# A change to a kernel

A Trainium2 kernel in raw Bass. Each change is traced through the code before it is run; then its result is given, and at the end why.

## The inputs

From the reference program:

~~~python
kernel_name = 'mk_prb_d2_jaxref_r8_f5e472'
~~~

The reference program's inputs, by name, type and shape:

~~~text
L0_attn_x: float32 [4, 1024, 128]
L0_attn_w_ln_z: float32 [128, 128]
L0_attn_b_ln_z: float32 [128]
L0_attn_w_dt: float32 [128, 128]
L0_attn_b_dt: float32 [128]
L0_attn_w_y: float32 [128, 128]
L0_attn_b_y: float32 [128]
L0_attn_w_yact: float32 [128, 128]
L0_attn_b_yact: float32 [128]
L0_attn_h0: float32 [128]
L0_attn_w_fc: float32 [512, 128]
L0_attn_b_fc: float32 [512]
L0_attn_w_fcact: float32 [512, 128]
L0_attn_b_fcact: float32 [512]
L0_attn_w_out: float32 [128, 512]
L0_attn_b_out: float32 [128]
L0_attn_g_sio: float32 [128]
L0_attn_g_ffn: float32 [128]
L0_ffn_kernel: bfloat16 [128, 128]
L0_ffn_input_scale: float32 [1]
L0_ffn_kernel_scale: float32 [1]
L0_ffn_bias: bfloat16 [128]
L1_attn_wq: float32 [128, 128]
L1_attn_w_down: float32 [128, 64]
L1_attn_wk_up: float32 [64, 128]
L1_attn_wv_up: float32 [64, 128]
L1_attn_wo: float32 [128, 128]
L1_ffn_Wg: float32 [8, 128, 512]
L1_ffn_Wu: float32 [8, 128, 512]
L1_ffn_Wd: float32 [8, 512, 128]
~~~

## The kernel

This version passes the check below. Parts that the changes do not touch are left out, as marked.

~~~python
from contextlib import ExitStack
import numpy as np
import concourse.bass as bass
from concourse import mybir
F32 = mybir.dt.float32
F16 = mybir.dt.float16
BF16 = mybir.dt.bfloat16
U32 = mybir.dt.uint32
ALU = mybir.AluOpType
ACT = mybir.ActivationFunctionType
AX = mybir.AxisListType
P = 128
B, T = 4, 1024
NT = T // P
HT = NT // 2
HALF = T // 2
FF0 = 4
NE, FE = 8, 4
SLOTS = NE * FE * 2
LAT = 64
H, D = 16, 8
G = 4
NG = H // G
PAGE = 32
LN_EPS, RMS_EPS = 1e-5, 1e-6
SCALE = float(1.0 / np.sqrt(np.float32(D)))
FIXED_ROW, MASK_ROW, MAX_ROW = 3 * D, 32, 96
S_ROWS, ST_ROWS = 96, 98
BIG = 60000.0
W_Z, W_DT, W_Y, W_YACT, W_FC, W_FCACT, W_OUT, NW0 = 0, 1, 2, 3, 4, 8, 12, 16
(V_BZ, V_BDT, V_BY, V_BYACT, V_H0, V_GSIO, V_GFFN, V_BOUT, V_SIN, V_SK, V_BFC) = range(11)
V_BFCACT, NV_IN = V_BFC + FF0, V_BFC + 2 * FF0
V_NBDT, V_RIN, V_RK, V_SC, NV = (NV_IN + i for i in range(5))
STATS1, RSTD1, XR, XN, XB, AMAX, QUANT0 = 0, 1, 2, 4, 6, 6, 7
B_IN, SCAN, SCALES, H_LO = 9, 10, 10, 12
# ... lines 36 to 38 left out
USES = [(4, "xrT0 xrT1"), (5, "z0 z1"), (8, "dt0 dt1"), (9, "yact0 yact1"), (10, "qT0"), (11, "y80"), (13, "y0 y1"),
# ... lines 40 to 43 left out
PE_USES = {}
# ... lines 45 to 47 left out
S_USES = [[(0, 0, 128, 0), (2, 0, 384, 128)], [(1, 0, 256, 0), (5, 512, 256, 256)],
          [(4, 512, 128, 0), (6, 512, 384, 128)], [(3, 0, 512, 0)], [(4, 0, 512, 0)], [(5, 0, 512, 0)],
          [(6, 0, 512, 0)], [(7, 0, 512, 0)], [(7, 512, 512, 0)]]
NS = G * len(S_USES)
assert sum(S0_SLOTS.values()) == NS
SETS = [[0], [1, 7], [2, 6], [3, 5], [4]]
def columns(j):
    return T - P * j
PACKS = []
# ... lines 57 to 61 left out
        for _h in range(0, G, 2):
            PACKS.append((_p, _h // 2, [(_h, 4, 0), (_h + 1, 4, columns(4))]))
NPACK = len(PACKS)
WHERE = {(h, j): (place, col) for _, place, items in PACKS for h, j, col in items}
PIECES = [[(j, c) for j in js for c in range(2) if P * j < HALF * (c + 1)] for js in SETS]
PV_BEHIND = {4 * p + 5 + i: [(0, p, i)] for p in range(3) for i in range(len(PIECES[p]))}
PV_BEHIND[16], PV_BEHIND[17] = [(0, 3, 0)], [(0, 3, 1), (0, 3, 2)]
PV_BEHIND[0] = [(1, 4, 0)]
assert [len(pieces) for pieces in PIECES] == [2, 3, 3, 3, 1]
MAX0_SLOT = 62
S_TAIL = [2, 2, 2, 2]
S_BEFORE = 4
S_BEHIND0 = [2, 2, 2, 2, 2, 2, 2, 2, 2, 2, 2, 2, 2, 2, 0, 0, 0, 0]
S_BEHIND = [2]*16 + [0, 0]
OUT_BEHIND, MAX_BEHIND, PO_BEHIND, FIN_BEHIND = 4, 16, 1, 2
EARLY = 2
LAG = 4
UNITS = [2, 3, 4, 12, 13, 14, 15, 16] * 2 + [33, 34, 36, 37, 38, 39, 40, 41]
UNITS_BEHIND = {}
for _u, _slot in enumerate(sorted(UNITS)):
    UNITS_BEHIND.setdefault(_slot, []).append(_u)
assert S_BEFORE + sum(S_BEHIND) == NS and sum(S_TAIL) + sum(S_BEHIND0) == NS
FRONT = [use for s in sorted(PE_USES) for use in PE_USES[s]]
S0 = [("s", 0, u) for u in range(NS)]
MAX0 = [("s", 0, NS), ("s", 0, NS + 1)]
S1 = [("s", 1, u) for u in range(sum(S_TAIL))]
FIN = [("fin", 0), ("fin", 1)]
def s_uses(g, k):
    before, behind = (sum(S_TAIL), S_BEHIND0) if g == 0 else (S_BEFORE, S_BEHIND)
    first = before + sum(behind[:k])
    return range(0 if k == 0 and g > 0 else first, first + behind[k])
def attention_order(fin):
    order = []
    for g in range(NG):
# ... lines 96 to 105 left out
BEFORE = FRONT + S0 + MAX0 + S1 + attention_order(False)
CYCLE = FRONT + S0 + MAX0 + S1 + attention_order(True)
LAST = FIN
assert len(BEFORE) % 2 == 0 and len(CYCLE) % 2 == 0
READER = {"xrT": ("xrT_lo", 2), "z": ("sz_ready", 2), "dt": ("a_ready", 2), "yact": ("yact_ready", 2),
# ... lines 111 to 115 left out
def read_by(n, use):
    kind = use[0]
    if kind == "s":
        _, g, u = use
        if u >= NS:
            return "maxrow_ready", 2 * NG * n + 2 * g + u - NS + 1
        return "scores_read", NS * (NG * n + g) + u + 1
    if kind == "o":
        return "att_ready", 2 * NG * n + 2 * use[1] + use[2] + 1
    name, per = READER[kind]
    return name, per * n + use[1] + (2 if kind in ("q", "qs") else 0) + 1
def position(n, use):
    if use[0] == "fin":
        return (LAST if isinstance(n, int) and n == B - 1 else CYCLE), n
    if isinstance(n, int) and n == 0:
        return BEFORE, None
    return CYCLE, n - 1
FEATURE = np.array([D * (G * g + h) + d for g in range(NG) for d in range(D) for h in range(G)])
def rope_tables():
    inv = 1.0 / 10000.0 ** (np.arange(0, D, 2, dtype=np.float32) / D)
    ang = np.outer(np.arange(T, dtype=np.float32), inv)
    d = FEATURE % D
    sign = np.where(d % 2 == 0, np.float32(-1), np.float32(1))[:, None]
    cos, sin = (f(ang).astype(np.float32).T[d // 2] for f in (np.cos, np.sin))
    return np.ascontiguousarray(cos), np.ascontiguousarray(sin * sign)
def fixed_rows():
    page = np.arange(T) // PAGE
    rows = np.arange(T // PAGE)[:, None]
    q, k = (np.zeros((n - FIXED_ROW, T), np.float16) for n in (MAX_ROW, ST_ROWS))
    at = slice(MASK_ROW - FIXED_ROW, MASK_ROW - FIXED_ROW + T // PAGE)
    q[at] = np.where(page[None] == rows, BIG, 0.0)
    k[at] = np.where(page[None] > rows, -BIG, 0.0)
    k[MAX_ROW - FIXED_ROW:] = 1.0
    return q, k
def build(nc, x, vecs, w0_in, w1_in, w1u_in, wf_in, k8, bias8, c_ident, c_cos, c_sin, c_maskq, c_maskk, out):
    with ExitStack() as ctx:
        def sb(name, shape, dt=F32):
            return ctx.enter_context(nc.sbuf_tensor(name, shape, dt))
        def ps(name, shape, dt=F32):
            return ctx.enter_context(nc.psum_tensor(name, shape, dt))
        sem = {}
# ... lines 157 to 169 left out
        ).split():
            sem[name] = ctx.enter_context(nc.semaphore(name))
# ... lines 172 to 179 left out
        WQ, WQS, WDN, WO = slice(0, 128), slice(128, 256), slice(256, 320), slice(320, 448)
        WK, WKS, WV = slice(0, 128), slice(128, 256), slice(256, 384)
# ... lines 182 to 202 left out
        x_nat = sb("x_nat", [P, NT, P])
# ... lines 204 to 210 left out
        y8 = tmp[:, 0, 0:HT * P // 2].bitcast(BF16).rearrange("p (t d) -> p t d", d=P)
# ... lines 212 to 222 left out
        QO = [sb(f"qo{i}", [P, G, T], F16) for i in range(3)]
        KO = [sb(f"ko{i}", [P, G, T], F16) for i in range(3)]
# ... lines 225 to 238 left out
        y_out = x1
# ... lines 240 to 244 left out
        ring = [ps(f"ring{i}", [P, HALF]) for i in range(2)]
        ring16 = [r[:].bitcast(F16) for r in ring]
        HC = [slice(0, HALF), slice(HALF, T)]
        def tiles(c):
            return slice(HT * c, HT * c + HT)
        def index_and_before(n, use):
            order, cycle = position(n, use)
            i = order.index(use)
            before = i // 2
            if cycle is not None:
                before = before + len(BEFORE) // 2 + cycle * (len(CYCLE) // 2)
            return order, i, before
        def tail_uses(i):
            return range(sum(S_TAIL[:i]), sum(S_TAIL[:i + 1]))
        def filled(b, g):
            return (2 if g % 3 == 0 else 1) * b + g // 3 + 1
        def s0_uses(s):
            first = sum(m for t, m in S0_SLOTS.items() if t < s)
            return range(first, first + S0_SLOTS.get(s, 0))
        def bank(n, use):
            return index_and_before(n, use)[1] % 2
        def wait_full(eng, n, use):
            _, i, before = index_and_before(n, use)
            eng.wait_ge(ring_full[i % 2], before + 1)
        def wait_free(eng, n, use):
            order, i, _ = index_and_before(n, use)
            if order is BEFORE and i < 2:
                return
            if i >= 2:
                last = order[i - 2]
                m = n if order is LAST else n + (use[0] == "fin") - (last[0] == "fin")
            else:
                last = CYCLE[len(CYCLE) - 2 + i]
                m = n if use[0] == "fin" else n - 1
            name, value = read_by(m, last)
            eng.wait_ge(sem[name], value)
        block = ctx.enter_context(nc.Block())
        @block.sync
        def _(sp):
            def load_x(n):
                sp.dma_start(x_nat[:], x[bass.ds(n, 1)].rearrange("b (t p) d -> p (b t) d", p=P)
                             ).then_inc(sem["x_loaded"], 16)
# ... lines 287 to 297 left out
            def stage_unit(u):
                if u >= 4:
                    sp.wait_ge(sem["wf_lo"], u - 3)
                sp.dma_start(stage[u % 4], wf_in[:, u, :]).then_inc(w_staged[u % 4], 16)
# ... lines 302 to 308 left out
            def scatter(b, g, parts="kq"):
                i = g % 3
                rows = slice(D * G * g, D * G * (g + 1))
                for part in parts:
                    operand, rotated, order = (KO, kh, (0, 1, 0)) if part == "k" else (QO, qh, (0, 0, 1))
                    for at, which in enumerate(order):
                        sp.dma_start(operand[i][D * at:D * at + D, :, :], rotated[rows, which, :]).then_inc(qk_loaded[i], 16)
            def put_max(b, g):
                sp.wait_ge(sem["maxrow_ready"], 2 * NG * b + 2 * g + 2)
                for s in range(2):
                    sp.dma_start(QO[g % 3][MAX_ROW + s:MAX_ROW + s + 1, :, :], maxrow[:, s, :]).then_inc(max_loaded[g % 3], 16)
            def first_groups(n):
                for part in "kq":
                    for half in ("hi", "lo"):
                        sp.wait_ge(sem[f"{part}_{half}"], 2 * n + 2)
                    scatter(n, 0, part)
                for g in (1, 2):
                    scatter(n, g)
            def attention(b, fin):
                put_max(b, 0)
                if fin:
                    sp.wait_ge(sem["up_full"], SLOTS * b)
                for name in ("xT_hi", "xT_lo"):
                    sp.wait_ge(sem[name], 2 * b + 2)
                sp.dma_start(exT[:], xT[:]).then_inc(sem["handed_over"], 16)
                if fin:
                    store(b - 1)
                put_max(b, 1)
                sp.wait_ge(sem["st_full"], NPACK * (NG * b + 1))
                scatter(b, 3)
                put_max(b, 2)
                put_max(b, 3)
            def store(b):
                for c in range(2):
                    sp.wait_ge(sem["y_ready"], 2 * b + c + 1)
                    sp.dma_start(out[bass.ds(b, 1)].rearrange("b (t p) d -> p (b t) d", p=P)[:, tiles(c), :],
                                 y_out[:, tiles(c), :]).then_inc(sem["stored"], 16)
            first_groups(0)
            attention(0, False)
# ... lines 348 to 355 left out
        STEPS = 7
        @block.gpsimd
        def _(pool):
            nc.gpsimd.memset(ln_eps[:], LN_EPS)
            nc.gpsimd.memset(rms_eps[:], RMS_EPS)
            nc.gpsimd.memset(neg_half[:], -0.5).then_inc(sem["half_made"], 1)
            pool.wait_ge(sem["half_made"], 1)
            def weights(u):
                pool.wait_ge(sem["wf_hi"], u + 1)
                nc.gpsimd.tensor_tensor(wf[:, u, 1, :], stage[u % 4], wf[:, u, 0, :], ALU.subtract).then_inc(sem["wf_lo"], 1)
            def chain(n, first):
                count = [first]
                def link(ins):
                    ins.then_inc(sem["pool_steps"], 1)
                    count[0] += 1
                    pool.wait_ge(sem["pool_steps"], STEPS * n + count[0])
                return link
            MEAN, VAR = mv[:, :, 0], mv[:, :, 1]
            def rstd1(n):
                pool.wait_ge(sem["stats1"], n + 1)
                link = chain(n, 0)
                link(nc.gpsimd.tensor_tensor(st[:, 0, :], VAR, ln_eps[:], ALU.add))
                link(nc.gpsimd.tensor_tensor(st[:, 2, :], st[:, 0, :], rms_eps[:], ALU.mult))
                link(nc.gpsimd.tensor_tensor(st[:, 1, :], st[:, 2, :], VAR, ALU.add))
                nc.gpsimd.tensor_tensor(st[:, 3, :], st[:, 1, :], neg_half[:], ALU.pow).then_inc(sem["ln1_ready"], 1)
            def rstd2(n):
                pool.wait_ge(sem["stats2"], n + 1)
                link = chain(n, 3)
                link(nc.gpsimd.tensor_tensor(st[:, 0, :], MEAN, MEAN, ALU.mult))
                link(nc.gpsimd.tensor_tensor(st[:, 1, :], st[:, 0, :], VAR, ALU.add))
                link(nc.gpsimd.tensor_tensor(st[:, 0, :], st[:, 1, :], rms_eps[:], ALU.add))
                nc.gpsimd.tensor_tensor(st[:, 4, :], st[:, 0, :], neg_half[:], ALU.pow).then_inc(sem["r2_ready"], 1)
            def rstd3(n):
                pool.wait_ge(sem["stats3"], n + 1)
                link = chain(n, 6)
                link(nc.gpsimd.tensor_tensor(st[:, 0, :], VAR, ln_eps[:], ALU.add))
                nc.gpsimd.tensor_tensor(st[:, 5, :], st[:, 0, :], neg_half[:], ALU.pow).then_inc(sem["ln2_ready"], 1)
            def front(n, s):
                if s == RSTD1:
                    rstd1(n)
                if s == RSTD1 + 2:
                    nc.gpsimd.tensor_tensor(st[:, 2, :], st[:, 0, :], neg_half[:], ALU.pow).then_inc(sem["ln1_ready"], 1)
                if s == RSTD2:
                    rstd2(n)
                if s == RSTD3:
                    rstd3(n)
                for name, i in PE_USES.get(s - 1, ()):
                    if name in ("ks", "qs"):
                        hi, lo, dst = ("k_hi", "k_lo", kh) if name == "ks" else ("q_hi", "q_lo", qh)
                        pool.wait_ge(sem[hi], 2 * n + i + 1)
                        nc.gpsimd.tensor_tensor(dst[:, 1, HC[i]], misc[:, i, :], dst[:, 0, HC[i]], ALU.subtract
                                                ).then_inc(sem[lo], 1)
                    if name == "fc":
                        f, c = i // 2, i % 2
                        pool.wait_ge(sem["hid_hi"], 2 * FF0 * n + i + 1)
                        nc.gpsimd.tensor_tensor(hid[:, f, T + HALF * c:T + HALF * c + HALF], hid32[i % 2],
                                                hid[:, f, HALF * c:HALF * c + HALF], ALU.subtract).then_inc(sem["hid_lo"], 1)
            def expert_lo(b, s):
                pool.wait_ge(sem["e_hi"], SLOTS * b + s + 1)
                nc.gpsimd.tensor_tensor(e_lo[s % 5], h32[s % 3], e_hi[s % 5], ALU.subtract).then_inc(sem["e_lo"], 1)
            def experts(b, more):
                for s in range(SLOTS + 1):
                    if s:
                        expert_lo(b, s - 1)
                    if more and s < SLOTS:
                        front(b + 1, s)
# ... lines 422 to 429 left out
        def _(pe):
            def three(o, whi, wlo, xhi, xlo, start, stop, inc=None):
                nc.tensor.matmul(o, whi, xhi, start=start, stop=False)
                nc.tensor.matmul(o, whi, xlo, start=False, stop=False)
                mm = nc.tensor.matmul(o, wlo, xhi, start=False, stop=stop)
                if inc is not None:
                    mm.then_inc(inc, 1)
            def turn(n, use, src, idt, dst=None):
                wait_free(pe, n, use)
                i = bank(n, use)
                r = (dst or ring)[i]
                for t in range(HT):
                    mm = nc.tensor.transpose(r[:, P * t:P * t + P], src(HT * use[-1] + t), idt)
                mm.then_inc(ring_full[i], 1)
            def product(n, use, w, at, xs, c, rows=P, m=P):
                wait_free(pe, n, use)
                i = bank(n, use)
                three(ring[i][0:m, :], w[0:rows, 0, at], w[0:rows, 1, at], xs[0:rows, 0, HC[c]],
                      xs[0:rows, 1, HC[c]], True, True, ring_full[i])
            def w0block(at):
                return w0[:, :, at, :]
# ... lines 451 to 530 left out
            def maxima(b, g):
                pe.wait_ge(sem["max_steps"], 3 * (NG * b + g + 1))
                for s in range(2):
                    use = ("s", g, NS + s)
                    wait_free(pe, b, use)
                    i = bank(b, use)
                    nc.tensor.transpose(ring16[i][0:G * NT, 0:P], mhl[:, s, :], ident16[:]).then_inc(ring_full[i], 1)
            def front(n, s):
                for use in PE_USES.get(s, ()):
                    front_use(n, use)
            def first_scores(n, s, i):
                for u in s0_uses(s)[i:i + 1]:
                    scores(n, 0, u)
            def first_maxima(n, s):
                if s == MAX0_SLOT:
                    maxima(n, 0)
# ... lines 547 to 582 left out
            def output(b, g):
                for c in range(2):
                    pe.wait_ge(sem["po_ready"], 2 * (NG * b + g) + c + 1)
                    turn(b, ("o", g, c), lambda t: po[:, P * t:P * t + P], ident[:])
            def finish(b):
                for c in range(2):
                    pe.wait_ge(sem["fT_ready"], 2 * b + c + 1)
                    turn(b, ("fin", c), lambda t: fT[:, P * t:P * t + P], ident[:])
            def attention(b, fin):
                for g in range(NG):
                    for k in range(NPACK):
                        pieces = [(g - back, p, i) for back, p, i in PV_BEHIND.get(k, ()) if g >= back]
                        uses = list(s_uses(g, k)) if g + 1 < NG else []
                        if k == 0 and g > 0:
                            for u in uses[:S_BEFORE]:
                                scores(b, g + 1, u)
                            uses = uses[S_BEFORE:]
                        for step in range(max(len(uses), 1 + len(pieces))):
                            if step < len(uses):
                                scores(b, g + 1, uses[step])
                            if step == 0:
                                pack(b, g, k)
                            elif step <= len(pieces):
                                times_v(b, *pieces[step - 1])
                        if k == OUT_BEHIND and g > 0:
                            output(b, g - 1)
                        if k == FIN_BEHIND and g == 0 and fin:
                            finish(b - 1)
                        if k == MAX_BEHIND and g + 1 < NG:
                            maxima(b, g + 1)
                times_v(b, NG - 1, len(SETS) - 1, 0)
                gate_up(b, 0)
                output(b, NG - 1)
                gate_up(b, 1)
                pe.wait_ge(sem["att_ready"], 2 * NG * (b + 1))
                for c in range(2):
                    turn(b, ("attT", c), lambda t: att[:, t, :], ident[:])
                for c in range(2):
                    pe.wait_ge(sem["attT_lo"], 2 * b + c + 1)
                    three(acc[c][:], w1[:, 0, WO], w1[:, 1, WO], attT[:, 0, HC[c]], attT[:, 1, HC[c]], True, False)
                    for t in range(HT):
                        nc.tensor.matmul(acc[c][:, P * t:P * t + P], x2[:, HT * c + t, :], ident[:], start=False, stop=False)
            def unit(s):
                return s // (2 * FE), s // 2 % FE, s % 2
# ... lines 627 to 641 left out
            def down(b, s):
                e, f, c = unit(s)
                pe.wait_ge(sem["e_lo"], SLOTS * b + s + 1)
                ws = slice(P * f, P * f + P)
                three(acc[c][:], wf[:, 3 * e + 2, 0, ws], wf[:, 3 * e + 2, 1, ws], e_hi[s % 5], e_lo[s % 5],
                      False, s >= SLOTS - 2, sem["down_done"])
            def experts(b, more):
                for s in range(SLOTS + LAG):
                    if s < SLOTS:
                        if s >= EARLY:
                            gate_up(b, s, b + 1 if more else None)
                        if more:
                            front(b + 1, s)
                            first_scores(b + 1, s, 1)
                    if s >= LAG:
                        down(b, s - LAG)
                    if more and s < SLOTS:
                        first_scores(b + 1, s, 2)
                        first_maxima(b + 1, s)
                    if more and s >= SLOTS:
                        for u in tail_uses(s - SLOTS):
                            scores(b + 1, 1, u)
# ... lines 664 to 681 left out
        def _(act):
            act.wait_ge(sem["w0_loaded"], 2 * 16)
            for i in range(2):
                nc.scalar.activation(w0[:, 0, 8 * i:8 * i + 8, :].rearrange("p a b -> p (a b)"), w0nat[:, T * i:T * i + T],
                                     ACT.Copy).then_inc(sem["w0_hi"], 1)
            act.wait_ge(sem["w1_loaded"], 2 * 16)
            nc.scalar.activation(w1[:, 0, :], w1nat, ACT.Copy).then_inc(sem["w1_hi"], 1)
            nc.scalar.activation(w1u[:, 0, :], w1unat, ACT.Copy).then_inc(sem["w1_hi"], 1)
            act.wait_ge(sem["vec_loaded"], 16)
            act.wait_ge(sem["vec_steps"], 1)
            def vcol(i):
                return vec[:, i:i + 1]
            def hi_of(n, use, dst, name, scale=1.0, rows=P):
                wait_full(act, n, use)
                nc.scalar.activation(dst[0:rows, 0, HC[use[1]]], ring[bank(n, use)][0:rows, :], ACT.Copy,
                                     scale=scale).then_inc(sem[name], 1)
            def front_use(n, use):
# ... lines 699 to 702 left out
                elif name == "z":
                    if isinstance(n, int) and c == 0:
                        act.wait_ge(sem["w0_lo"], 2)
                    wait_full(act, n, use)
                    nc.scalar.activation(sz[:, HC[c]], r[:], ACT.Sigmoid, bias=vcol(V_BZ)).then_inc(sem["sz_ready"], 1)
                elif name == "dt":
                    wait_full(act, n, use)
                    nc.scalar.activation(sdt[:, HC[c]], r[:], ACT.Sigmoid, bias=vcol(V_BDT)).then_inc(sem["sdt_ready"], 1)
                    nc.scalar.activation(a_dec[:, HC[c]], r[:], ACT.Sigmoid, scale=-1.0,
                                         bias=vcol(V_NBDT)).then_inc(sem["a_ready"], 1)
                elif name == "yact":
                    wait_full(act, n, use)
                    nc.scalar.activation(sy[:, HC[c]], r[:], ACT.Silu, bias=vcol(V_BYACT)).then_inc(sem["yact_ready"], 1)
                elif name == "qT":
                    wait_full(act, n, use)
                    nc.scalar.activation(qT[:, HC[c]], ring16[bank(n, use)][:, 0:HALF], ACT.Copy).then_inc(sem["qT_ready"], 1)
                elif name == "xr2T":
                    hi_of(n, use, xrT, "xr2T_hi", vcol(V_GFFN))
                elif name == "fcact":
                    if c >= 2:
                        act.wait_ge(sem["hid_ready"], 2 * FF0 * n + c - 1)
                    wait_full(act, n, use)
                    nc.scalar.activation(gated[:, c % 2, :], r[:], ACT.Silu,
                                         bias=vcol(V_BFCACT + c // 2)).then_inc(sem["fcact_ready"], 1)
                elif name == "out":
                    wait_full(act, n, use)
                    nc.scalar.activation(oT[:, HC[c]], r[:], ACT.Identity, bias=vcol(V_BOUT)).then_inc(sem["oT_ready"], 1)
                elif name == "xT":
# ... lines 731 to 733 left out
                elif name == "v":
                    wait_full(act, n, use)
                    nc.scalar.activation(v1[:, tiles(c), :, 0:D], r[:].rearrange("p (t h d) -> p t h d", t=HT, h=H),
                                         ACT.Copy).then_inc(sem["v_ready"], 1)
            def front_hi(n, use):
                name, c = use
                if name == "fc":
                    act.wait_ge(sem["hid_ready"], 2 * FF0 * n + c + 1)
                    nc.scalar.activation(hid[:, c // 2, HALF * (c % 2):HALF * (c % 2) + HALF], hid32[c % 2],
                                         ACT.Copy).then_inc(sem["hid_hi"], 1)
                elif name in ("ks", "qs"):
                    which, dst = ("k_hi", kh) if name == "ks" else ("q_hi", qh)
                    act.wait_ge(sem["rot_ready"], 4 * n + (0 if name == "ks" else 2) + c + 1)
                    nc.scalar.activation(dst[:, 0, HC[c]], misc[:, c, :], ACT.Copy).then_inc(sem[which], 1)
            def front(n, s):
                for use in PE_USES.get(s, ()):
                    front_use(n, use)
                for use in PE_USES.get(s - 1, ()):
                    front_hi(n, use)
                if s == SCAN + 1:
                    act.wait_ge(sem["h_ready"], n + 1)
                    nc.scalar.activation(h_hl[:, 0, :], hT, ACT.Copy).then_inc(sem["h_hi"], 1)
            def weights(u):
                act.wait_ge(w_staged[u % 4], 16 * (u // 4 + 1))
                nc.scalar.activation(wf[:, u, 0, :], stage[u % 4], ACT.Copy).then_inc(sem["wf_hi"], 1)
            def copy_out(b, g):
                act.wait_ge(sem["pv_done"], len(SETS) * (NG * b + g + 1))
                for c in range(2):
                    nc.scalar.activation(po[:, HC[c]], acc[c][:], ACT.Copy).then_inc(sem["po_ready"], 1)
            def finish(b):
                for c in range(2):
                    act.wait_ge(sem["down_done"], SLOTS * b + SLOTS - 1 + c)
                    nc.scalar.activation(fT[:, HC[c]], acc[c][:], ACT.Copy).then_inc(sem["fT_ready"], 1)
            def attention(b, fin):
                if fin:
                    finish(b - 1)
                for g in range(NG):
                    for k in range(NPACK):
                        p, place, items = PACKS[k]
                        n = sum(columns(j) for _, j, _ in items)
                        buf = (len(SETS) * g + p) % 2
                        if place == 0 and (g > 0 or p >= 2):
                            act.wait_ge(sem["pv_done"], len(SETS) * (NG * b + g) + p - 1)
                        act.wait_ge(sem["st_full"], NPACK * (NG * b + g) + k + 1)
                        nc.scalar.activation(probs[:, buf, place, 0:n], pair[k % 2][:, 0:n], ACT.Exp,
                                             scale=SCALE).then_inc(sem["exp_done"], 1)
                        if k == PO_BEHIND and g > 0:
                            copy_out(b, g - 1)
                copy_out(b, NG - 1)
                expert_silu(b, 0)
                for c in range(2):
                    use = ("attT", c)
                    wait_full(act, b, use)
                    nc.scalar.activation(attT[:, 0, HC[c]], ring[bank(b, use)][:], ACT.Copy).then_inc(sem["attT_hi"], 1)
            def expert_silu(b, s):
                if s >= 2:
                    act.wait_ge(sem["h32_ready"], SLOTS * b + s - 1)
                act.wait_ge(sem["gate_full"], SLOTS * b + s + 1)
                nc.scalar.activation(sg[:, s % 2, :], pair[0][:, HC[s % 2]], ACT.Silu).then_inc(sem["silu_ready"], 1)
            def expert_hi(b, s):
                if s >= 5:
                    act.wait_ge(sem["down_done"], SLOTS * b + s - 4)
                act.wait_ge(sem["h32_ready"], SLOTS * b + s + 1)
                nc.scalar.activation(e_hi[s % 5], h32[s % 3], ACT.Copy).then_inc(sem["e_hi"], 1)
            def experts(b, more):
                for s in range(SLOTS + 1):
                    if 1 <= s < SLOTS:
                        expert_silu(b, s)
                    if s:
                        expert_hi(b, s - 1)
                    if more and s < SLOTS:
                        front(b + 1, s)
            for s in range(SLOTS):
                front(0, s)
                for u in UNITS_BEHIND.get(s, ()):
                    weights(u)
            attention(0, False)
            with act.Fori(0, B - 1) as b:
                experts(b, True)
                attention(b + 1, True)
            experts(B - 1, False)
            finish(B - 1)
        @block.vector
        def _(dve):
            def col(i):
                return vec[:, i:i + 1]
            nc.vector.memset(v1[:, :, :, D:D + 1], 1.0).then_inc(sem["v_ones"], 1)
            for z in acc:
                ins = nc.vector.memset(z[:], 0.0)
            ins.then_inc(sem["outs_made"], 1)
            dve.wait_ge(sem["vec_loaded"], 16)
            dve.wait_ge(sem["ident_loaded"], 16)
            nc.vector.tensor_copy(ident16[:], ident[:])
            nc.vector.tensor_scalar(col(V_NBDT), col(V_BDT), -1.0, None, ALU.mult)
            nc.vector.reciprocal(col(V_RIN), col(V_SIN))
            nc.vector.reciprocal(col(V_RK), col(V_SK))
            nc.vector.tensor_tensor(col(V_SC), col(V_SIN), col(V_SK), ALU.mult).then_inc(sem["vec_steps"], 1)
            dve.wait_ge(sem["vec_steps"], 1)
            def quantise(dst, src, rcp, shape, step, parts=(0, 1)):
                v, m = (tmp[:, i, 0:shape[0] * shape[1]] for i in range(2))
                v3 = v.rearrange("p (a b) -> p a b", b=shape[1])
                m3 = m.rearrange("p (a b) -> p a b", b=shape[1])
                if 0 in parts:
                    step(nc.vector.tensor_scalar(v3, src, rcp, None, ALU.mult))
                    step(nc.vector.tensor_scalar(m.bitcast(U32), v.bitcast(U32), 0x7F800000, None, ALU.bitwise_and))
                    step(nc.vector.tensor_scalar(m, m, 2.0 ** -6, 1.5 * 2.0 ** 20, ALU.max, ALU.mult))
                if 1 in parts:
                    step(nc.vector.tensor_tensor(v, v, m, ALU.add))
                    return nc.vector.tensor_tensor(dst, v3, m3, ALU.subtract)
            def weights_lo():
                for i in range(2):
                    dve.wait_ge(sem["w0_hi"], i + 1)
                    nc.vector.tensor_tensor(w0[:, 1, 8 * i:8 * i + 8, :].rearrange("p a b -> p (a b)"),
                                            w0nat[:, T * i:T * i + T],
                                            w0[:, 0, 8 * i:8 * i + 8, :].rearrange("p a b -> p (a b)"),
                                            ALU.subtract).then_inc(sem["w0_lo"], 1)
                dve.wait_ge(sem["w1_hi"], 2)
                nc.vector.tensor_tensor(w1[:, 1, :], w1nat, w1[:, 0, :], ALU.subtract).then_inc(sem["w1_lo"], 1)
                nc.vector.tensor_tensor(w1u[:, 1, :], w1unat, w1u[:, 0, :], ALU.subtract).then_inc(sem["w1_lo"], 1)
            def quantise_kernel():
                count = [1]
                def link(ins):
                    ins.then_inc(sem["vec_steps"], 1)
                    count[0] += 1
                    dve.wait_ge(sem["vec_steps"], count[0])
# ... lines 859 to 864 left out
                link(quantise(k8q[:].rearrange("p (a b) -> p a b", a=1), k8b[:].rearrange("p (a b) -> p a b", a=1),
                              col(V_RK), (1, P), link))
                nc.vector.tensor_tensor(k8q[:], k8q[:], big, ALU.add).then_inc(sem["kq_ready"], 1)
                dve.wait_ge(sem["kq_ready"], 1)
            def lo_of(n, use, dst, hi, name, scale=1.0, rows=P):
                c = use[1]
                dve.wait_ge(sem[hi], 2 * n + c + 1)
                nc.vector.scalar_tensor_tensor(dst[0:rows, 1, HC[c]], ring[bank(n, use)][0:rows, :], scale,
                                               dst[0:rows, 0, HC[c]], ALU.mult, ALU.subtract).then_inc(sem[name], 1)
            def row_stats(src, half):
                for t in range(HT * half, HT * half + HT):
                    ins = nc.vector.bn_stats(raw6[:, t, :], src[:, t, :])
                return ins
            def aggregate(rows, name, n):
                dve.wait_ge(sem[rows], n + 1)
                dve.sem_inc(sem["rows_counted"], 1)
                for t in range(NT):
                    ins = nc.vector.bn_aggr(mv[:, t, :], raw6[:, t, :])
                ins.then_inc(sem[name], 1)
            QSTEPS = 8
            def centred(dst, src, scale_row, half):
                for t in range(HT * half, HT * half + HT):
                    ins = nc.vector.tensor_scalar(dst[:, t, :], src[:, t, :], mv[:, t, 0:1], st[:, scale_row, t:t + 1],
                                                  ALU.subtract, ALU.mult)
                return ins
            def quantise_half(n, half, part):
                k = [4 * half + 3 * part]
                def step(ins):
                    ins.then_inc(sem["quant_steps"], 1)
                    k[0] += 1
                    dve.wait_ge(sem["quant_steps"], QSTEPS * n + k[0])
                last = quantise(qb[:, tiles(half), :], xb[:, tiles(half), :], col(V_RIN), (HT, P), step, (part,))
                if part:
                    last.then_inc(sem["q_ready"], 1)
            def scale_of_tokens(n):
                dve.wait_ge(sem["amax_ready"], n + 1)
                nc.vector.tensor_scalar(amax[:], amax[:], col(V_RIN), 464.0, ALU.mult, ALU.is_gt).then_inc(sem["sc_ready"], 1)
                dve.wait_ge(sem["sc_ready"], 3 * n + 1)
                nc.vector.tensor_scalar(amax[:], amax[:], 3e38, 3e38, ALU.mult, ALU.mult).then_inc(sem["sc_ready"], 1)
                dve.wait_ge(sem["sc_ready"], 3 * n + 2)
                nc.vector.tensor_scalar(sc_tok[:], amax[:], 0.0, col(V_SC), ALU.mult, ALU.add).then_inc(sem["sc_ready"], 1)
            def front_use(n, use):
                name, c = use
                r = ring[bank(n, use)]
                r3 = r[:].rearrange("p (t d) -> p t d", d=P)
                if name == "xrT":
                    lo_of(n, use, xrT, "xrT_hi", "xrT_lo", col(V_GSIO))
                elif name == "y8":
                    wait_full(dve, n, use)
                    dve.wait_ge(sem["sc_ready"], 3 * n + 3)
                    if c == 1:
                        dve.wait_ge(sem["x_y8_ready"], 2 * n + 1)
                    for t in range(HT):
                        ins = nc.vector.tensor_scalar(y8[:, t, :], r[:, P * t:P * t + P],
                                                      sc_tok[:, HT * c + t:HT * c + t + 1], None, ALU.mult)
                    ins.then_inc(sem["y8_read"], 1)
                    dve.wait_ge(sem["y8_read"], 2 * n + c + 1)
                    nc.vector.tensor_tensor(y8, y8, bias_bc[:].rearrange("p (o d) -> p o d", o=1).to_broadcast([P, HT, P]),
                                            ALU.add).then_inc(sem["y8_ready"], 1)
                    dve.wait_ge(sem["y8_ready"], 2 * n + c + 1)
                    nc.vector.tensor_tensor(x_nat[:, tiles(c), :], x_nat[:, tiles(c), :], y8, ALU.add
                                            ).then_inc(sem["x_y8_ready"], 1)
                elif name == "y":
                    wait_full(dve, n, use)
                    dve.wait_ge(sem["yact_ready"], 2 * n + c + 1)
                    nc.vector.scalar_tensor_tensor(yT[:, HC[c]], r[:], col(V_BY), sy[:, HC[c]],
                                                   ALU.add, ALU.mult).then_inc(sem["yT_ready"], 1)
                elif name == "ynat":
                    wait_full(dve, n, use)
                    nc.vector.tensor_tensor(x1[:, tiles(c), :], r3, xn[:, tiles(c), :], ALU.add).then_inc(sem["x1_ready"], 1)
                elif name == "xr2T":
                    lo_of(n, use, xrT, "xr2T_hi", "xr2T_lo", col(V_GFFN))
                elif name == "fc":
                    if c >= 2:
                        dve.wait_ge(sem["hid_lo"], 2 * FF0 * n + c - 1)
                    dve.wait_ge(sem["fcact_ready"], 2 * FF0 * n + c + 1)
                    wait_full(dve, n, use)
                    nc.vector.scalar_tensor_tensor(hid32[c % 2], r[:], col(V_BFC + c // 2), gated[:, c % 2, :],
                                                   ALU.add, ALU.mult).then_inc(sem["hid_ready"], 1)
                elif name == "onat":
                    wait_full(dve, n, use)
                    nc.vector.tensor_tensor(x2[:, tiles(c), :], r3, x1[:, tiles(c), :], ALU.add).then_inc(sem["onat_read"], 1)
                    dve.wait_ge(sem["onat_read"], 2 * n + c + 1)
                    dve.wait_ge(sem["x_y8_ready"], 2 * n + c + 1)
                    nc.vector.tensor_tensor(x2[:, tiles(c), :], x2[:, tiles(c), :], x_nat[:, tiles(c), :],
                                            ALU.add).then_inc(sem["x2_ready"], 1)
                elif name == "xT":
                    lo_of(n, use, xT, "xT_hi", "xT_lo")
# ... lines 953 to 960 left out
                elif name in ("ks", "qs"):
# ... lines 962 to 967 left out
                    dve.wait_ge(sem["rope2"], j + 1)
                    nc.vector.tensor_tensor(misc[:, c, :], tmp[:, 0, :], tmp[:, 1, :], ALU.add).then_inc(sem["rot_ready"], 1)
            def half_of(s, first):
                return s - first if s in (first, first + 1) else None
            def front(n, s):
                if s == STATS1:
                    dve.wait_ge(sem["x_loaded"], 16 * n + 16)
                    row_stats(x_nat, 0)
                    row_stats(x_nat, 1).then_inc(sem["rows1"], 1)
                if s == RSTD1:
                    aggregate("rows1", "stats1", n)
                if (half := half_of(s, XR)) is not None:
                    dve.wait_ge(sem["ln1_ready"], 2 * n + 1)
                    centred(xr, x_nat, 3, half).then_inc(sem["xr_ready"], 1)
                if s == H_LO:
                    dve.wait_ge(sem["h_hi"], n + 1)
# ... lines 984 to 988 left out
                if s == SCAN:
                    dve.wait_ge(sem["b_ready"], 2 * n + 2)
                    dve.wait_ge(sem["a_ready"], 2 * n + 2)
                    nc.vector.tensor_tensor_scan(hT, a_dec, sz, col(V_H0), ALU.mult, ALU.add).then_inc(sem["h_ready"], 1)
                if (half := half_of(s, XR2)) is not None:
                    dve.wait_ge(sem["r2_ready"], n + 1)
# ... lines 995 to 1002 left out
                if (half := half_of(s, XN)) is not None:
                    dve.wait_ge(sem["ln1_ready"], 2 * n + 2)
                    centred(xn, x_nat, 2, half).then_inc(sem["xn_ready"], 1)
                if s == XB:
                    dve.wait_ge(sem["xn_ready"], 2 * n + 2)
# ... lines 1008 to 1022 left out
                if (part := half_of(s, QUANT1)) is not None:
                    dve.wait_ge(sem["x_y8_ready"], 2 * n + 1)
                    quantise_half(n, 1, part)
                if (half := half_of(s, STATS3)) is not None:
# ... lines 1027 to 1032 left out
            def first_scores(n, s, places):
                for u in s0_uses(s)[places]:
                    scores(n, 0, u)
                    if u == NS - 1:
                        maxima_steps(n, 0)
                if s == MAX0_SLOT and places.stop is None:
                    maxima_rows(n, 0)
# ... lines 1040 to 1055 left out
            def maxima_steps(b, g):
                m = mx[g % 2]
                done = 3 * (NG * b + g)
                dve.wait_ge(sem["scores_read"], NS * (NG * b + g + 1))
                nc.vector.tensor_tensor(m[:, :, 4:8], m[:, :, 4:8], m[:, :, 8:12], ALU.max).then_inc(sem["max_steps"], 1)
                dve.wait_ge(sem["max_steps"], done + 1)
                parts = [mhl[:, s, :].rearrange("p (h i) -> p h i", h=G) for s in range(2)]
                nc.vector.tensor_scalar(parts[0], m[:, :, 0:8], -1.0, None, ALU.mult).then_inc(sem["max_steps"], 1)
                dve.wait_ge(sem["max_steps"], done + 2)
                nc.vector.scalar_tensor_tensor(parts[1], m[:, :, 0:8], -1.0, parts[0], ALU.mult, ALU.subtract
                                               ).then_inc(sem["max_steps"], 1)
            def maxima_rows(b, g):
                for s in range(2):
                    use = ("s", g, NS + s)
                    wait_full(dve, b, use)
                    if s == 0 and not (isinstance(b, int) and b == 0 and g == 0):
                        before = (g - 1) % NG
                        dve.wait_ge(max_loaded[before % 3], 32 * (filled(b, before) if g else 2 * b))
                    nc.vector.tensor_copy(maxrow[:, s, :], ring16[bank(b, use)][0:G * NT, 0:P]).then_inc(sem["maxrow_ready"], 1)
            def output(b, g):
                if g == 0 and not isinstance(b, int):
                    dve.wait_ge(sem["stored"], 32 * b)
                for c in range(2):
                    use = ("o", g, c)
                    no = 2 * (NG * b + g) + c
                    r = ring[bank(b, use)][:].rearrange("p (t h r) -> p t h r", t=HT, h=G)
                    wait_full(dve, b, use)
                    nc.vector.reciprocal(rden[:, c], r[:, :, :, D]).then_inc(sem["rden_ready"], 1)
                    dve.wait_ge(sem["rden_ready"], no + 1)
                    nc.vector.tensor_tensor(att[:, tiles(c), 32 * g:32 * g + 32].rearrange("p t (h d) -> p t h d", h=G),
                                            r[:, :, :, 0:D],
                                            rden[:, c].rearrange("p t (h o) -> p t h o", o=1).to_broadcast([P, HT, G, D]),
                                            ALU.mult).then_inc(sem["att_ready"], 1)
            def finish(b):
                for c in range(2):
                    use = ("fin", c)
                    wait_full(dve, b, use)
                    nc.vector.tensor_copy(y_out[:, tiles(c), :], ring[bank(b, use)][:].rearrange("p (t d) -> p t d", d=P)
                                          ).then_inc(sem["y_ready"], 1)
            def attention(b, fin):
                for g in range(NG):
                    for k in range(NPACK):
                        if g + 1 < NG:
                            for u in s_uses(g, k):
                                scores(b, g + 1, u)
                                if u == NS - 1:
                                    maxima_steps(b, g + 1)
                        if k == OUT_BEHIND and g > 0:
                            output(b, g - 1)
                        if k == FIN_BEHIND and g == 0 and fin:
                            finish(b - 1)
                    if g + 1 < NG:
                        maxima_rows(b, g + 1)
                output(b, NG - 1)
                for c in range(2):
                    dve.wait_ge(sem["attT_hi"], 2 * b + c + 1)
                    nc.vector.tensor_tensor(attT[:, 1, HC[c]], ring[bank(b, ("attT", c))][:], attT[:, 0, HC[c]], ALU.subtract
                                            ).then_inc(sem["attT_lo"], 1)
            def expert_gated(b, s):
                if s >= 3:
                    dve.wait_ge(sem["e_lo"], SLOTS * b + s - 2)
                dve.wait_ge(sem["silu_ready"], SLOTS * b + s + 1)
                dve.wait_ge(sem["up_full"], SLOTS * b + s + 1)
                nc.vector.tensor_tensor(h32[s % 3], pair[1][:, HC[s % 2]], sg[:, s % 2, :], ALU.mult).then_inc(sem["h32_ready"], 1)
            def experts(b, more):
                for s in range(SLOTS):
                    if more:
                        first_scores(b + 1, s, slice(0, 1))
                    expert_gated(b, s)
                    if more:
                        front(b + 1, s)
                        first_scores(b + 1, s, slice(1, None))
                if more:
                    for u in range(sum(S_TAIL)):
                        scores(b + 1, 1, u)
            for s in range(SLOTS):
                front(0, s)
                first_scores(0, s, slice(0, None))
                if s == 1:
                    weights_lo()
                if s == 3:
                    quantise_kernel()
            for u in range(sum(S_TAIL)):
                scores(0, 1, u)
            attention(0, False)
            with dve.Fori(0, B - 1) as b:
                experts(b, True)
                attention(b + 1, True)
            experts(B - 1, False)
            finish(B - 1)
def stacked(blocks):
    return np.ascontiguousarray(np.concatenate(blocks, axis=1))
def kernel(**inputs):
    import concourse.bacc as bacc
    from concourse.bass_utils import run_bass_kernel_spmd
    nc = bacc.Bacc("TRN2", target_bir_lowering=False, num_devices=1)
    a = {name: np.asarray(v) for name, v in inputs.items()}
    cos, sin = rope_tables()
    maskq, maskk = fixed_rows()
    def att0(name):
        return a[f"L0_attn_{name}"]
    def spread(v):
        return np.broadcast_to(v, (P,))
    vectors = [att0(n) for n in ("b_ln_z", "b_dt", "b_y", "b_yact", "h0", "g_sio", "g_ffn", "b_out")]
    vectors += [spread(a["L0_ffn_input_scale"]), spread(a["L0_ffn_kernel_scale"])]
    vectors += list(att0("b_fc").reshape(FF0, P)) + list(att0("b_fcact").reshape(FF0, P))
    w0 = [att0(n).T for n in ("w_ln_z", "w_dt", "w_y", "w_yact")]
    w0 += [att0(n)[P * f:P * f + P].T for n in ("w_fc", "w_fcact") for f in range(FF0)]
    w0 += [att0("w_out")[:, P * f:P * f + P].T for f in range(FF0)]
    partner = FEATURE ^ 1
    wq, wk = a["L1_attn_wq"], a["L1_attn_wk_up"]
    experts = np.stack([a["L1_ffn_Wg"], a["L1_ffn_Wu"],
                        a["L1_ffn_Wd"].reshape(NE, FE, P, P).transpose(0, 2, 1, 3).reshape(NE, P, FE * P)], axis=1)
    arrays = {
        "x": a["L0_attn_x"], "vecs": np.stack(vectors, axis=1), "w0_in": stacked(w0),
        "w1_in": stacked([wq[:, FEATURE], wq[:, partner], a["L1_attn_w_down"], a["L1_attn_wo"]]),
        "w1u_in": stacked([wk[:, FEATURE], wk[:, partner], a["L1_attn_wv_up"]]),
        "wf_in": experts.reshape(3 * NE, P, FE * P).transpose(1, 0, 2),
        "k8": a["L0_ffn_kernel"], "bias8": a["L0_ffn_bias"],
        "c_ident": np.eye(P, dtype=np.float32), "c_cos": cos, "c_sin": sin, "c_maskq": maskq, "c_maskk": maskk}
    arrays = {name: np.ascontiguousarray(v) for name, v in arrays.items()}
    args = [nc.dram_tensor(n, v.shape, mybir.dt.from_np(v.dtype), kind="ExternalInput").ap() for n, v in arrays.items()]
    y = nc.dram_tensor("y", (B, T, P), F32, kind="ExternalOutput").ap()
    build(nc, *args, y)
    r = run_bass_kernel_spmd(nc, [arrays], core_ids=[0])
    return r.results[0]["y"]
~~~

## The check

Each version is built for the chip and then run in the instruction-level simulator with its race detector on. The run must end, and the outputs must be finite and agree with the reference within bounds. A version can fail by a data race, a semaphore race, a deadlock, NaN or inf, wrong values, a read of memory that it has not written, or a refusal by the build. The simulator fills memory that was never written with NaN and refuses most reads of bytes that still belong to an earlier tile.

## Change 1, to the kernel above

~~~diff
--- before.py
+++ after.py
@@ -400,6 +400,10 @@
                 if s == RSTD3:
                     rstd3(n)
                 for name, i in PE_USES.get(s - 1, ()):
+                    if name == "y8":
+                        pool.wait_ge(sem["y8_ready"], 2 * n + i + 1)
+                        nc.gpsimd.tensor_tensor(x_nat[:, tiles(i), :], x_nat[:, tiles(i), :], y8, ALU.add
+                                                ).then_inc(sem["x_y8_ready"], 1)
                     if name in ("ks", "qs"):
                         hi, lo, dst = ("k_hi", "k_lo", kh) if name == "ks" else ("q_hi", "q_lo", qh)
                         pool.wait_ge(sem[hi], 2 * n + i + 1)
@@ -760,6 +764,12 @@
                 act.wait_ge(sem["pv_done"], len(SETS) * (NG * b + g + 1))
                 for c in range(2):
                     nc.scalar.activation(po[:, HC[c]], acc[c][:], ACT.Copy).then_inc(sem["po_ready"], 1)
+            def result(b):
+                for c in range(2):
+                    use = ("fin", c)
+                    wait_full(act, b, use)
+                    nc.scalar.activation(y_out[:, tiles(c), :], ring[bank(b, use)][:].rearrange("p (t d) -> p t d", d=P),
+                                         ACT.Copy).then_inc(sem["y_ready"], 1)
             def finish(b):
                 for c in range(2):
                     act.wait_ge(sem["down_done"], SLOTS * b + SLOTS - 1 + c)
@@ -779,6 +789,8 @@
                                              scale=SCALE).then_inc(sem["exp_done"], 1)
                         if k == PO_BEHIND and g > 0:
                             copy_out(b, g - 1)
+                        if k == FIN_BEHIND and g == 0 and fin:
+                            result(b - 1)
                 copy_out(b, NG - 1)
                 expert_silu(b, 0)
                 for c in range(2):
@@ -813,6 +825,7 @@
                 attention(b + 1, True)
             experts(B - 1, False)
             finish(B - 1)
+            result(B - 1)
         @block.vector
         def _(dve):
             def col(i):
@@ -921,9 +934,6 @@
                     dve.wait_ge(sem["y8_read"], 2 * n + c + 1)
                     nc.vector.tensor_tensor(y8, y8, bias_bc[:].rearrange("p (o d) -> p o d", o=1).to_broadcast([P, HT, P]),
                                             ALU.add).then_inc(sem["y8_ready"], 1)
-                    dve.wait_ge(sem["y8_ready"], 2 * n + c + 1)
-                    nc.vector.tensor_tensor(x_nat[:, tiles(c), :], x_nat[:, tiles(c), :], y8, ALU.add
-                                            ).then_inc(sem["x_y8_ready"], 1)
                 elif name == "y":
                     wait_full(dve, n, use)
                     dve.wait_ge(sem["yact_ready"], 2 * n + c + 1)
@@ -1086,12 +1096,6 @@
                                             r[:, :, :, 0:D],
                                             rden[:, c].rearrange("p t (h o) -> p t h o", o=1).to_broadcast([P, HT, G, D]),
                                             ALU.mult).then_inc(sem["att_ready"], 1)
-            def finish(b):
-                for c in range(2):
-                    use = ("fin", c)
-                    wait_full(dve, b, use)
-                    nc.vector.tensor_copy(y_out[:, tiles(c), :], ring[bank(b, use)][:].rearrange("p (t d) -> p t d", d=P)
-                                          ).then_inc(sem["y_ready"], 1)
             def attention(b, fin):
                 for g in range(NG):
                     for k in range(NPACK):
@@ -1102,8 +1106,6 @@
                                     maxima_steps(b, g + 1)
                         if k == OUT_BEHIND and g > 0:
                             output(b, g - 1)
-                        if k == FIN_BEHIND and g == 0 and fin:
-                            finish(b - 1)
                     if g + 1 < NG:
                         maxima_rows(b, g + 1)
                 output(b, NG - 1)
@@ -1142,7 +1144,6 @@
                 experts(b, True)
                 attention(b + 1, True)
             experts(B - 1, False)
-            finish(B - 1)
 def stacked(blocks):
     return np.ascontiguousarray(np.concatenate(blocks, axis=1))
 def kernel(**inputs):
~~~

### Trace

1. The hunks in order.
- Pool `front`: new branch for `y8`. It waits `y8_ready`, adds `y8` (bf16 view of `tmp[:, 0]`) into `x_nat[:, tiles(i), :]`, and increments `x_y8_ready`.
- ACT: new `result(b)`. It waits for the ring on `("fin", c)`, copies a PSUM ring bank into `y_out` (the same tensor as `x1`), and increments `y_ready`.
- ACT `attention`: `result(b - 1)` at g = 0, k = `FIN_BEHIND` = 2, if `fin`.
- ACT tail: `result(B - 1)` after `finish(B - 1)`.
- DVE `front_use`: the wait on `y8_ready` and the add into `x_nat` are removed.
- DVE: `finish` and its two calls are removed.

2. Legality of the Pool add. Operands are `x_nat` (fp32), `y8` (bf16) and output `x_nat`, each [128, 4, 128], all in SBUF and starting at partition 0. No PSUM operand appears. Each core works on its own 16 partitions, input and output alike, so the Trainium skill's GPSIMD warning about consecutive Pool instructions reading another core's partitions does not bite. Closed.

3. Who writes `y8` before Pool reads it? DVE writes it from PSUM, waits `y8_read`, adds the bias and posts `ALU.add).then_inc(sem["y8_ready"], 1)`. Pool waits `2 * n + i + 1`: 1 and 2 for n = 0, 3 and 4 for n = 1, 7 and 8 for n = 3. The counts match one increment per half. Closed by that wait.

4. Is anything on DVE still reading the old `x_nat` when Pool writes? `row_stats` reads it at slot 0, `centred(xr, ...)` at 2 and 3, `centred(xn, ...)` at 4 and 5. `y80` is at slot 11. VectorE is a strict FIFO, and the `y8_ready` increment comes from a later DVE instruction. `xn` has also been waited for (`xn_ready` 2n+2) at XB. Closed.

5. Can DVE overwrite `y8`'s bytes while Pool reads them? For half 0 the next `tmp` writers are QUANT1 and `y81`. QUANT1 begins with `dve.wait_ge(sem["x_y8_ready"], 2 * n + 1)`, and `y8` with c = 1 has the same wait. Both now wait for Pool's increment.
For half 1 the next printed `tmp` writer is the rope, whose projections need `xT`, which comes from `x2`. `onat` waits `dve.wait_ge(sem["x_y8_ready"], 2 * n + c + 1)`, that is 2n+2 for c = 1, before `x2_ready` rises. At the next input, the first quantise follows all of this on the DVE queue. Closed by the onat wait.

6. Readers of the summed `x_nat`: `onat` waits for half c before adding it. For n = 1 the values are 3 and 4. Pool posts them in the order i = 0, 1, and only Pool now increments `x_y8_ready`. The guard of `load_x` is left out. The last read of `x_nat` is still `onat` on DVE, and that read follows the Pool write, so any guard covering that read covers the write too.

7. Could Pool and DVE wait on each other? Pool adds half 0 in slot 12, because `PE_USES.get(s - 1, ())` reaches `y80` of slot 11. Before that it does `expert_lo(b, 11)`, which waits `e_hi` from ACT iteration 12 (`expert_silu(b, 12)`, then `expert_hi(b, 11)`). Those need `h32_ready` for s = 11, posted by DVE's `expert_gated(b, 11)` ahead of its slot 11 front, and PE's gate/up for 12, two stages after one whose `h32` is done. Neither needs DVE's later QUANT1.
The printed schedule has `qT0` at 10, `y80` at 11, `y0 y1` at 13, so `qT1` cannot block ACT before slot 12. Pool reaches its add and DVE's QUANT1 goes on. Parts of `gate_up` and `front` are left out; no printed line gives a cycle.

8. The first input: Pool's unit loop is partly left out. Units fall at slots 2, 3, 4, 12 and later, two each at 2, 3, 4. Before slot 12 Pool has six units, each fed by ACT (`wf_hi`) and staging. Staging waits only on earlier `wf_lo`, so no wait there points at `x_y8_ready`. The steps counter is also safe: the new add does not increment `pool_steps`, so `STEPS` = 7 (3 + 3 + 1) holds.

9. Legality of the ACT copy: PSUM fp32 input of 512 columns seen as [128, 4, 128], SBUF fp32 output, `ACT.Copy`. ScalarE reads PSUM and writes SBUF. `Copy` is among the functions the Trainium skill's ScalarE page calls filler in every table set. Closed.

10. Ring counts for `fin`. `wait_full(act, b, use)` computes the same value as the DVE version did, since the helper depends only on n and use. In the loop, `result(b - 1)` gets n = 0, 1, 2 with cycle = n. The tail has n = 3: order `LAST`, positions 0 and 1, before = `len(BEFORE) // 2 + 3 * (len(CYCLE) // 2)`. Ring banks are refilled only after `wait_free`; the `fin` entry of READER is left out, but `y_ready` is still the one counter posted after this read, with the same values 2b+1 and 2b+2. No bank is overwritten under ACT, and DVE reads other uses behind their own waits.

11. Does moving the copy to ACT create a cycle? PE does `pack(b, 0, 2)`, then `finish(b - 1)`, which waits `fT_ready` (ACT `finish`, at the start of `attention`) and ring freedom. ACT issues exp k = 2 and then waits for the two `fin` fills. PE's `finish` precedes `pack` 3, so it needs no later exp. Ring entries before `fin` are scores freed by DVE, whose order no longer holds `fin`, and those reads wait on PE only. Closed by PE's order at k = 2.

12. Is ACT's write to `y_out` = `x1` ordered with earlier uses? DVE last reads `x1` of input b in `onat`, before `x2_ready`, `xT`, the scores and hence PE's `fin` fill. The `wait_free` of `fin` also covers DVE up to the ring use two before.
Older stores: DVE's `output(b, 0)` waits `stored` 32 * b. With b = 1 that is store 0 done; with b = 3 it is 96, stores 0 to 2. PE's attT transposes wait for all `att_ready`, and ACT waits for them. So a later `result` starts after the previous store, the tail included.

13. A later use of `x1`: DVE's `ynat` for input b+1 comes after DVE's own `stored` wait. SP's `store` waits `y_ready` before reading, and `y_ready` now follows ACT's writes. So ACT write, store and DVE write are chained. That wait needs ACT at g = 0, k = 2, while DVE waits at g = 1, k = 4; SP in between needs `put_max(b, 0)`, `up_full` and `xT`, none of which waits on that DVE point. Closed.

14. Removed waits. The DVE wait on `y8_ready` guarded only the removed add; Pool carries it now. The removed `finish` waits move with the copy. `y_ready` has one incrementer, ACT, so no wait can be met by mixed increments.

15. Weighing. Values are unchanged: the same fp32 adds and a plain copy. The riskiest new access is Pool's read of `y8` in `tmp`, closed by the `x_y8_ready` waits of QUANT1, of `y81` and of `onat`. Left-out `tmp` users and aliases are the remaining doubt. The forecast is a pass.

Verdict before the run: it passes the check (chance of passing: 87 in 100).

### Result

The version passed the check.

## Why change 1 passed

A near version deadlocked:

~~~text
DeadlockException: Deadlock detected!
simulate(): machine quiescent with 11 timeline(s) still parked — deadlock:
  Core 0: PE waits for ACT, ACT waits for PE.
  The program has branches, so an instruction said to be still to come may never run.
  Core 0: PE is stuck at I-3558 (Matmult, kernel.py:533): y_ready (Sem210) is 0 and must be >= 1. ACT I-6531 (Activation, kernel.py:772) would add 1, but comes 2 instructions after I-6527, where ACT is stuck; 3 more instructions would add to it.
[cut]
~~~

From that version to this one:

~~~diff
--- before.py
+++ after.py
@@ -75,5 +75,4 @@
 S_BEHIND = [2]*16 + [0, 0]
 OUT_BEHIND, MAX_BEHIND, PO_BEHIND, FIN_BEHIND = 4, 16, 1, 2
-RESULT_BEHIND = 3
 EARLY = 2
 LAG = 4
@@ -791,5 +790,5 @@
                         if k == PO_BEHIND and g > 0:
                             copy_out(b, g - 1)
-                        if k == RESULT_BEHIND and g == 0 and fin:
+                        if k == FIN_BEHIND and g == 0 and fin:
                             result(b - 1)
                 copy_out(b, NG - 1)
~~~

The change could most easily have broken at the place of `result(b - 1)` in ACT's queue. Once the copy moves to ACT, the ring banks used by `fin` are freed by ACT's `y_ready`, and ACT's queue also holds the exps.

PE runs `finish(b - 1)` at k = 2. At k = 3, `S_BEHIND0[3]` is 2, so PE issues `scores(b, g + 1, uses[step])` before `pack(b, g, k)`. A ring use two places after `("fin", 0)` must wait, by `last = order[i - 2]`, for `y_ready` 2n + 1, which is 1 for n = 0.

In the near version `RESULT_BEHIND` is 3, so `result` stands after exp 3. Exp 3 waits for `st_full` of pack 3, which PE issues only behind that score. The message shows this: PE is stuck with `y_ready` 0 and "must be >= 1", and the incrementing ACT I-6531 comes 2 instructions after the stuck I-6527. I-6527 is likely exp 3, and PE's matmult likely a score, since `scores` and `attention_order` are left out.

`if k == FIN_BEHIND and g == 0 and fin:` puts the copy behind exp 2, so it needs only pack 2 and the `fin` fills, and `y_ready` rises before exp 3 is reached. The rule comes from the code's queue order and the message.

The trace in hindsight. The forecast was right. Step 11 decided it: it asked about a PE and ACT cycle and placed the `fin` fills before `pack` 3 and the copy after exp 2. It is incomplete. It looked at "Ring entries before `fin`" and not at the score behind it, which waits for `y_ready` before pack 3; that is the edge the near version's deadlock shows. Steps 5, 6, 7, 8 and 10 rested partly on left-out lines: the rope and other `tmp` users, the guard of `load_x`, `gate_up`, Pool's unit loop and READER's `fin` entry. The pass settles those doubts for the simulated run only; a chip run is not run.

To carry over. When a ring bank's reader moves to another engine, find the producer's next wait on that bank's release, and check that the new reader's queue puts the copy before any instruction needing work the producer issues after that wait.
